# A change to a kernel

A Trainium2 kernel in raw Bass. Each change is traced through the code before it is run; then its result is given, and at the end why.

## The inputs

From the reference program:

~~~python
kernel_name = 'mk_adj_ffn_d1_adj_r2_1599d5'
~~~

The reference program's inputs, by name, type and shape:

~~~text
x: float32 [8, 1024, 128]
adj: float32 [8, 1024, 1024]
L0_gnn_epsilon: float32 []
L0_gnn_W1: float32 [128, 512]
L0_gnn_b1: float32 [512]
L0_gnn_rms_weight: float32 [512]
L0_gnn_W2: float32 [512, 128]
L0_gnn_b2: float32 [128]
L0_ffn_Wg: float32 [8, 128]
L0_ffn_bg: float32 [8]
L0_ffn_W1: float32 [8, 512, 128]
L0_ffn_b1: float32 [8, 512]
L0_ffn_W2: float32 [8, 128, 512]
L0_ffn_b2: float32 [8, 128]
~~~

## The kernel

This version passes the check below. Parts that the changes do not touch are left out, as marked.

~~~python
from contextlib import ExitStack
import numpy as np
import concourse.bass as bass
from concourse import mybir
FP32 = mybir.dt.float32
BF16 = mybir.dt.bfloat16
I32 = mybir.dt.int32
ALU = mybir.AluOpType
ACT = mybir.ActivationFunctionType
AX = mybir.AxisListType
P = 128
def build(nc, x, adj, eps, W1, b1, rms_w, W2, b2, Wg, bg, F1, fb1, F2, fb2, out):
    B, N, D = x.shape
    H = W1.shape[1]
    E = Wg.shape[0]
    TOK = B * N
    NT = TOK // P
    TPB = N // P
    GT = 4
    GTOK = GT * P
    NG = NT // GT
    GPB = TPB // GT
    assert GPB == 2
    HC = H // P
    TILE = 256
    J = TILE // P
    NTILE = (2 * TOK + E * (TILE - 1)) // TILE
    MAXT = TOK // TILE
    R = TOK + TILE
    SPARE = NTILE - 2 * TOK // TILE
    ROW = D + 1
    NOWHERE = 1.0e6
    CW1, CB1, CW2, CB2 = 0, H, H + HC, H + HC + H
    WROW = CB2 + D
    BIG = 3.0e38
    slots = nc.dram_tensor("slots", [E * R + SPARE * TILE, ROW], FP32, kind="Internal").ap()
    pairs_out = nc.dram_tensor("pairs_out", [2 * TOK, D], FP32, kind="Internal").ap()
    ctx = ExitStack()
    with ctx:
        def sb(name, shape, dt=FP32):
            return ctx.enter_context(nc.sbuf_tensor(name, shape, dt))
        def sem(name):
            return ctx.enter_context(nc.semaphore(name))
        x_all = sb("x_all", [P, NT, D])
        adj_in = [sb(f"adj_in{i}", [P, GT, N]) for i in range(2)]
        adjT = sb("adjT", [P, 4, GTOK])
        xn = sb("xn", [P, TPB, D])
        aggT = [sb(f"aggT{i}", [P, GTOK]) for i in range(2)]
        hb = sb("hb", [P, GT, H])
        hn = sb("hn", [P, GT, H])
        siluT = sb("siluT", [P, HC, GTOK])
        rows = [sb(f"rows{i}", [P, 2, GT, ROW]) for i in range(2)]
        xn2T = sb("xn2T", [P, GTOK])
        weights = sb("weights", [P, E, WROW])
# ... lines 55 to 57 left out
        b2s = sb("b2s", [P, D])
        bgs = sb("bgs", [P, E])
        epss = sb("epss", [P, 1])
        NS = HC + E * HC + E
        small = sb("small", [NS, D])
        smallT = sb("smallT", [P, NS])
        rmsT, fb1T, WgT = smallT[:, 0:HC], smallT[:, HC:HC + E * HC], smallT[:, HC + E * HC:NS]
        ident = sb("ident", [P, P])
# ... lines 66 to 72 left out
        place_id = sb("place_id", [P, 2, NT])
        pad_rows = sb("pad_rows", [P, J, ROW])
        ss = sb("ss", [P, GT])
        rms_var = sb("rms_var", [P, GT])
        rms_rstd = sb("rms_rstd", [P, GT])
        st1 = sb("st1", [P, TPB, 6])
        mv1 = sb("mv1", [P, TPB, 2])
        ve1 = sb("ve1", [P, TPB])
        rstd1 = sb("rstd1", [P, TPB])
        st2 = sb("st2", [P, GT, 6])
        mv2 = sb("mv2", [P, GT, 2])
        ve2 = sb("ve2", [P, GT])
        rstd2 = sb("rstd2", [P, GT])
# ... lines 86 to 96 left out
        dest = [sb(f"dest{i}", [P, 2, GT], I32) for i in range(2)]
# ... lines 98 to 124 left out
        def bank(name):
            return ctx.enter_context(nc.psum_tensor(name, [P, 512], FP32))
# ... lines 127 to 129 left out
        ps_y = bank("ps_y")
        ps_x = bank("ps_x")
        ps_g = bank("ps_g")
        s_x0 = sem("x0_in")
        s_xr = sem("x_rest_in")
        s_adj = [sem(f"adj_in_sem{i}") for i in range(2)]
        s_const = sem("const_in")
        s_F1 = sem("F1_in")
        s_F2 = sem("F2_in")
        s_fb2 = sem("fb2_in")
        s_ident = sem("ident_ready")
        s_made = sem("constants_made")
        s_smallT = sem("small_transposed")
        s_smallc = sem("small_copied")
        s_epsid = sem("eps_ident_ready")
        s_epsadd = sem("eps_added")
# ... lines 146 to 152 left out
        s_hb = sem("hb_ready")
        s_ss = sem("squares_summed")
        s_rms = sem("rms_rstd_ready")
        s_hn = sem("hn_ready")
        s_hT = sem("hn_transposed")
# ... lines 158 to 160 left out
        s_xb = sem("x_plus_b2_ready")
# ... lines 162 to 164 left out
        s_rs2 = sem("ln2_rstd_ready")
        s_row1 = sem("rows_first_ready")
        s_row2 = sem("rows_second_ready")
        s_xT = sem("xn2_transposed")
        s_xTc = sem("xn2T_ready")
        s_gate = sem("gate_done")
        s_both = sem("choices_ready")
        s_rank = sem("ranks_done")
        s_base = sem("base_updated")
        s_dest = sem("dest_ready")
        s_scat = [sem(f"rows_scattered{i}") for i in range(2)]
        s_dve = sem("dve_order")
        s_act = sem("act_order")
        s_pool = sem("pool_order")
        s_turn = sem("pool_turns")
        s_spare = sem("spare_rows_filled")
        s_tails = sem("tails_filled")
        s_table = sem("table_ready")
        s_wT = sem("weights_transposed")
        s_wTa = sem("weights_copied_act")
        s_wTd = sem("weights_copied_dve")
        s_fb1c = sem("fb1_copied")
        s_slot = [sem(f"slot_in{i}") for i in range(4)]
        s_wcur = [sem(f"wcur_in{i}") for i in range(4)]
# ... lines 189 to 205 left out
        def wait(eng, s, v):
            if not (isinstance(v, int) and v <= 0):
                eng.wait_ge(s, v)
        class Order:
            def __init__(self, eng, s, links):
                self.eng, self.s, self.links, self.base, self.k = eng, s, links, 0, 0
            def step(self, base):
                self.base, self.k = base, 0
            def link(self, ins):
                self.k += 1
                ins.then_inc(self.s, 1)
                self.eng.wait_ge(self.s, self.base + self.k)
            def end(self):
                assert self.k <= self.links, self.k
                if self.k < self.links:
                    self.eng.sem_inc(self.s, self.links - self.k)
        def first_part(eng, step, last):
            def peeled(g):
                step(g, g % 2, g // 2)
            for g in range(4):
                peeled(g)
            with eng.Fori(2, B - 1) as b:
                for par in range(2):
                    step(b * 2 + par, par, b)
            for g in range(NG - 2, last + 1):
                peeled(g)
        def has(g, lag):
            return not isinstance(g, int) or 0 <= g - lag < NG
        LOOPED = (NTILE - 4) // 4
        def second_part(eng, step, lag):
            for t in range(4):
                step(t, t)
            with eng.Fori(1, 1 + LOOPED) as i:
                for k in range(4):
                    step(i * 4 + k, k)
            for t in range(4 + 4 * LOOPED, NTILE + lag):
                step(t, t % 4)
        def live(t, lag):
            return not isinstance(t, int) or 0 <= t - lag < NTILE
        def turn(t, k, n):
            return (t - k % n) // n if isinstance(t, int) else None
        block = ctx.enter_context(nc.Block())
        @block.sync
        def _(sp):
            sp.dma_start(x_all[:, 0:TPB, :], x_t[:, 0:TPB, :]).then_inc(s_x0, 16)
            sp.dma_start(adj_in[0][:, :, :], adj_g[0]).then_inc(s_adj[0], 16)
            sp.dma_start(adj_in[1][:, :, :], adj_g[1]).then_inc(s_adj[1], 16)
            sp.dma_start(x_all[:, TPB:NT, :], x_t[:, TPB:NT, :]).then_inc(s_xr, 16)
            with sp.Fori(1, B) as b:
                for par in range(2):
                    sp.wait_ge(s_tp, b * (2 * TPB) + (par - 1) * TPB)
                    sp.dma_start(adj_in[par][:, :, :],
                                 adj_g[bass.ds(b * 2 + par, 1)].rearrange("o p t m -> (o p) t m")
                                 ).then_inc(s_adj[par], 16)
            sp.wait_ge(s_tp, TPB * (NG - 1))
            sp.dma_start(F1raw, F1.rearrange("e (c p) d -> p (e c) d", p=P)).then_inc(s_F1, 16)
            sp.wait_ge(s_tp, TPB * NG)
            sp.dma_start(F2raw, F2.rearrange("e d h -> d e h")).then_inc(s_F2, 16)
            sp.wait_ge(s_table, 1)
            for e in range(E):
                row = sp.value_load(tail[0:1, e:e + 1], min_val=e * R, max_val=e * R + TOK)
                sp.dma_start(slots[bass.ds(row, TILE), :].rearrange("(p j) c -> p j c", j=J),
                             pad_rows[:, :, :]).then_inc(s_tails, 16)
            sp.wait_ge(s_tails, 16 * E)
            sp.wait_ge(s_spare, 16 * SPARE)
            sp.wait_ge(s_scat[0], 16 * GT * NG)
            sp.wait_ge(s_scat[1], 16 * GT * NG)
            sp.wait_ge(s_wTa, E)
            sp.wait_ge(s_wTd, E)
            sp.wait_ge(s_fb1c, 1)
            sp.wait_ge(s_fb2, 16)
            def load(t, k):
                expert = sp.value_load(table[0:1, 0, bass.ds(t, 1)], min_val=0, max_val=E - 1)
                first = sp.value_load(table[0:1, 1, bass.ds(t, 1)], min_val=0,
                                      max_val=E * R + (SPARE - 1) * TILE)
                wait(sp, s_eT, t - 3)
                wait(sp, s_goes, t - 3)
                sp.dma_start(slot[k][:, :, :], slots[bass.ds(first, TILE), :]
                             .rearrange("(p j) c -> p j c", j=J)).then_inc(s_slot[k], 16)
                wait(sp, s_l2, t - 3)
                wait(sp, s_ye, t - 3)
                sp.dma_start(wcur[k],
                             weights[:, bass.ds(expert, 1), :].rearrange("p o w -> p (o w)")
                             ).then_inc(s_wcur[k], 16)
            second_part(sp, load, 0)
            for b in range(B):
                if b == 0:
                    for k in range(4):
                        n = (NTILE + 3 - k) // 4
                        sp.wait_ge(s_ysc[k], 16 * J * n)
                if b >= 2:
                    sp.wait_ge(s_out, b - 1)
                for c in range(2):
                    sp.dma_start(Yin[b % 2][:, c, :, :], y_t[:, c, b * TPB:(b + 1) * TPB, :]).then_inc(s_yin[b % 2], 16)
        @block.tensor
        def _(pe):
            pe.wait_ge(s_const, 16 * 10)
            pe.wait_ge(s_ident, 1)
            pe.transpose(ps_g[:, 0:NS], small[:, :], ident[0:NS, 0:NS]).then_inc(s_smallT, 1)
            def step(g, par, b):
                def T(m):
                    if m == 0:
                        pe.wait_ge(s_epsadd, 4 * g + 4)
                    wait(pe, s_evD if m % 2 else s_evA, 4 * g + m // 2)
                    for j in range(GT):
                        ins = pe.transpose(ps_t[m % 2][:, j * P:(j + 1) * P],
                                           adj_in[par][:, j, m * P:(m + 1) * P], ident[:, :])
                    ins.then_inc(s_tp, 1)
                def M(m):
                    if m == 0:
                        if par == 0:
                            pe.wait_ge(s_xn, b + 1)
                        wait(pe, s_agg, g)
                    pe.wait_ge(s_evD if m % 2 else s_evA, 4 * g + m // 2 + 1)
                    pe.matmul(ps_agg[:, :], xn[:, m, :], adjT[:, m % 4, :],
                              start=(m == 0), stop=(m == TPB - 1)).then_inc(s_mm, 1)
                def tm(m):
                    if has(g, 0):
                        T(m)
                        if m >= 1:
                            M(m - 1)
                tm(0)
                tm(1)
                tm(2)
                if has(g, 2):
                    q = g - 2
                    pe.wait_ge(s_row1, q + 1)
                    for j in range(GT):
                        ins = pe.transpose(ps_x[:, j * P:(j + 1) * P], rows[par][:, 0, j, 0:D], ident[:, :])
                    ins.then_inc(s_xT, 1)
                if has(g, 1):
                    q = g - 1
                    pe.wait_ge(s_agg, q + 1)
                    for j in range(GT):
                        if j < 2:
                            wait(pe, s_silu, 4 * q - 1 + j)
                        else:
                            pe.wait_ge(s_hb, 4 * q + j - 1)
                        pe.matmul(ps_h[j % 2][:, :], aggT[1 - par][:, j * P:(j + 1) * P], W1s[:, :],
                                  start=True, stop=True).then_inc(s_h, 1)
                tm(3)
                if has(g, 2):
                    q = g - 2
                    pe.wait_ge(s_xTc, q + 1)
                    if isinstance(q, int) and q == 0:
                        pe.wait_ge(s_smallc, 1)
                    wait(pe, s_base, q)
                    for j in range(GT):
                        ins = pe.matmul(ps_g[:, j * E:(j + 1) * E], xn2T[:, j * P:(j + 1) * P], WgT,
                                        start=True, stop=True)
                    ins.then_inc(s_gate, 1)
                tm(4)
                tm(5)
                if has(g, 1):
                    q = g - 1
                    pe.wait_ge(s_hn, q + 1)
                    for c in range(HC):
                        if c >= 2:
                            pe.wait_ge(s_silu, 4 * q + c - 1)
                        for j in range(GT):
                            ins = pe.transpose(ps_h[c % 2][:, j * P:(j + 1) * P],
                                               hn[:, j, c * P:(c + 1) * P], ident[:, :])
                        ins.then_inc(s_hT, 1)
                tm(6)
                if has(g, 2):
                    q = g - 2
# ... lines 372 to 379 left out
                    ins.then_inc(s_rank, 1)
                tm(7)
                if has(g, 1):
                    q = g - 1
                    pe.wait_ge(s_silu, 4 * q + 4)
                    wait(pe, s_x1, q)
                    for j in range(GT):
                        for c in range(HC):
                            ins = pe.matmul(ps_y[:, j * P:(j + 1) * P], siluT[:, c, j * P:(j + 1) * P],
                                            W2s[:, c, :], start=(c == 0), stop=(c == HC - 1))
                    ins.then_inc(s_y, 1)
                if has(g, 0):
                    M(TPB - 1)
            first_part(pe, step, NG + 1)
            pe.wait_ge(s_F1, 16)
            pe.wait_ge(s_F2, 16)
            for e in range(E):
                if e == 0:
                    pe.wait_ge(s_evA, 4 * NG)
                    pe.wait_ge(s_evD, 4 * NG)
                wait(pe, s_wTa, e)
                for c in range(HC):
                    ins = pe.transpose(ps_t[0][:, c * P:(c + 1) * P], F1raw[:, e * HC + c, :], ident[:, :])
                ins.then_inc(s_wT, 1)
                wait(pe, s_wTd, e)
                for c in range(HC):
                    ins = pe.transpose(ps_t[1][:, c * P:(c + 1) * P], F2raw[:, e, c * P:(c + 1) * P], ident[:, :])
                ins.then_inc(s_wT, 1)
# ... lines 408 to 410 left out
            def tile(t, k):
                if live(t, 0):
                    pe.wait_ge(s_slot[k], 16 * (t // 4 + 1) if isinstance(t, int) else t * 4 + (16 - 4 * k))
                    wait(pe, s_eTc, t - 1)
                    for j in range(J):
                        ins = pe.transpose(ps_e[k % 2][:, j * P:(j + 1) * P], slot[k][:, j, 0:D], ident[:, :])
                    ins.then_inc(s_eT, 1)
                if live(t, 1):
# ... lines 419 to 422 left out
                    for c in range(HC):
                        wait(pe, s_reluD if c % 2 else s_reluA, 2 * (u - 1) + c // 2 + 1)
                        pe.matmul(ps_1[c][:, 0:TILE], wcur[ku][:, CW1 + c * P:CW1 + (c + 1) * P],
                                  xeT[ku % 2][:, :], start=True, stop=True).then_inc(s_l1, 1)
                if live(t, 2):
                    u, ku = t - 2, (k - 2) % 4
# ... lines 429 to 431 left out
                    for j in range(J):
                        for c in range(HC):
                            ins = pe.matmul(ps_2[ku % 2][:, j * P:(j + 1) * P], hT[ku % 2][:, c, j * P:(j + 1) * P],
                                            wcur[ku][:, CW2 + c * D:CW2 + (c + 1) * D],
                                            start=(c == 0), stop=(c == HC - 1))
                    ins.then_inc(s_l2, 1)
            second_part(pe, tile, 2)
        @block.scalar
        def _(act):
            act.dma_start(small[0:HC, :], rms_w.rearrange("(c p) -> c p", p=P)).then_inc(s_const, 16)
            act.dma_start(small[HC:HC + E * HC, :], fb1.rearrange("e (c p) -> (e c) p", p=P)).then_inc(s_const, 16)
            act.dma_start(small[HC + E * HC:NS, :], Wg[:, :]).then_inc(s_const, 16)
            act.dma_start(epss[:, :], eps.to_broadcast([P, 1])).then_inc(s_const, 16)
            act.dma_start(W1s[:, :], W1[:, :]).then_inc(s_const, 16)
            act.dma_start(b1s[:, :], b1[None, :].to_broadcast([P, H])).then_inc(s_const, 16)
            act.dma_start(b2s[:, :], b2[None, :].to_broadcast([P, D])).then_inc(s_const, 16)
            act.dma_start(bgs[:, :], bg[None, :].to_broadcast([P, E])).then_inc(s_const, 16)
            act.dma_start(W2s[:, 0:2, :], W2[0:H // 2, :].rearrange("(c p) d -> p c d", p=P)).then_inc(s_const, 16)
            act.dma_start(W2s[:, 2:4, :], W2[H // 2:H, :].rearrange("(c p) d -> p c d", p=P)).then_inc(s_const, 16)
            act.dma_start(weights[:, :, CB2:CB2 + D], fb2[None, :, :].to_broadcast([P, E, D])).then_inc(s_fb2, 16)
            def step(g, par, b):
                def evac(m):
                    if has(g, 0):
                        act.wait_ge(s_tp, TPB * g + m + 1)
                        wait(act, s_mm, TPB * g + m - 3)
                        act.activation(adjT[:, m % 4, :], ps_t[m % 2][:, :], ACT.Copy).then_inc(s_evA, 1)
                evac(0)
                evac(2)
                if has(g, 2):
                    q = g - 2
                    act.wait_ge(s_xT, q + 1)
                    wait(act, s_gate, q)
                    act.activation(xn2T[:, :], ps_x[:, :], ACT.Copy).then_inc(s_xTc, 1)
                    act.wait_ge(s_row1, q + 1)
                    act.activation(rows[par][:, 1, :, 0:D], rows[par][:, 0, :, 0:D], ACT.Copy).then_inc(s_row2, 1)
                if has(g, 1):
                    q = g - 1
                    wait(act, s_rms, q)
                    wait(act, s_hT, 4 * q)
                    for j in range(GT):
                        act.wait_ge(s_hb, 4 * q + j + 1)
                        act.activation(hn[:, j, :], hb[:, j, :], ACT.Square,
                                       accum_out=ss[:, j:j + 1]).then_inc(s_ss, 1)
                evac(4)
                if has(g, 1):
                    q = g - 1
                    wait(act, s_y, q)
                    for c in range(HC):
                        act.wait_ge(s_hT, 4 * q + c + 1)
                        act.activation(siluT[:, c, :], ps_h[c % 2][:, :], ACT.Silu,
                                       scale=rmsT[:, c:c + 1]).then_inc(s_silu, 1)
                evac(6)
            act.wait_ge(s_smallc, 1)
            act.activation(weights[:, :, CB1:CB1 + HC], fb1T.rearrange("p (e c) -> p e c", c=HC),
                           ACT.Copy).then_inc(s_fb1c, 1)
            first_part(act, step, NG + 1)
            for e in range(E):
                act.wait_ge(s_wT, 2 * e + 1)
                act.activation(weights[:, e, CW1:CW1 + H], ps_t[0][:, :], ACT.Copy).then_inc(s_wTa, 1)
            ps_1 = [ps_agg, ps_h[0], ps_h[1], ps_x]
            def tile(t, k):
                if live(t, 1):
                    u, ku = t - 1, (k - 1) % 4
                    for c in (0, 2):
                        act.wait_ge(s_l1, 4 * u + c + 1)
                        wait(act, s_l2, u - 1)
                        act.activation(hT[ku % 2][:, c, :], ps_1[c][:, 0:TILE], ACT.Relu,
                                       bias=wcur[ku][:, CB1 + c:CB1 + c + 1]).then_inc(s_reluA, 1)
            second_part(act, tile, 1)
            act.wait_ge(s_base, NG)
            act.activation(prob[:, 1, :], gap[:, :], ACT.Exp).then_inc(s_exp, 1)
            for b in range(B):
                act.wait_ge(s_out, b + 1)
                act.dma_start(out_t[:, b * TPB:(b + 1) * TPB, :],
                              x_all[:, b * TPB:(b + 1) * TPB, :]).then_inc(s_stored, 16)
            act.wait_ge(s_stored, 16 * B)
        @block.gpsimd
        def _(pool):
# ... lines 510 to 522 left out
            pool.iota(place_id[:, :, :], [[TOK, 2], [P, NT]], base=0, channel_multiplier=1,
                      allow_small_or_imprecise_dtypes=True)
            pool.iota(falling[:, :, :], [[0, GT], [-1, E]], base=E, channel_multiplier=0,
                      allow_small_or_imprecise_dtypes=True)
            pool.iota(base0[:, :], [[R, E]], base=0, channel_multiplier=0, allow_small_or_imprecise_dtypes=True)
            pool.iota(step_k[:, :, :], [[0, E], [TILE, MAXT]], base=0, channel_multiplier=0,
                      allow_small_or_imprecise_dtypes=True)
            pool.iota(t_idx[:, :, :], [[1, NTILE], [0, E]], base=0, channel_multiplier=0,
                      allow_small_or_imprecise_dtypes=True)
            pool.iota(upto[:, :, :], [[1, E], [-1, E]], base=0, channel_multiplier=0,
                      allow_small_or_imprecise_dtypes=True)
            order.link(pool.memset(pad_rows[:, :, D:D + 1], NOWHERE))
            pool.memset(both_pad := both[:, GT:GT + 1, :], 0.0).then_inc(s_made, 1)
            pool.wait_ge(s_const, 16 * 10)
            order.link(pool.tensor_scalar(eps_ident[:, :], ident[:, :], epss[:, 0:1], 1.0, ALU.mult, ALU.mult))
            for n in range(SPARE):
                r = E * R + n * TILE
                pool.dma_start(slots[r:r + TILE, :].rearrange("(p j) c -> p j c", j=J),
                               pad_rows[:, :, :]).then_inc(s_spare, 16)
            def inv_sqrt(square_, eps_, scratch, result, n, s_done):
                order.link(pool.tensor_tensor(scratch, square_, eps_[:, 0:n], ALU.add))
                pool.tensor_tensor(result, scratch, minus_half[:, 0:n], ALU.pow).then_inc(s_done, 1)
            def add_eps(g, par, b):
                pool.wait_ge(s_adj[par], 16 * b + 16)
                for j in range(GT):
                    col = (par * GT + j) * P
                    pool.tensor_tensor(adj_in[par][:, j, col:col + P], adj_in[par][:, j, col:col + P],
                                       eps_ident[:, :], ALU.add).then_inc(s_epsadd, 1)
            def x_plus_b2(b):
                xv = x_all[:, bass.ds(b * TPB, TPB), :] if not isinstance(b, int) else x_all[:, b * TPB:(b + 1) * TPB, :]
                pool.tensor_tensor(xv, xv, b2s[:, None, :].broadcast_to([P, TPB, D]), ALU.add).then_inc(s_xb, 1)
            pool.wait_ge(s_mv1, 1)
            inv_sqrt(mv1[:, :, 1], ln_eps, ve1[:, :], rstd1[:, :], TPB, s_rs1)
            add_eps(0, 0, 0)
            order.end()
            def step(g, par, b):
                order.step((g + 1) * 4)
                if has(g, 3):
                    pool.wait_ge(s_dest, g - 2)
                    pool.wait_ge(s_row2, g - 2)
                if has(g, 1):
                    q = g - 1
                    pool.wait_ge(s_ss, 4 * q + 4)
                    wait(pool, s_hn, q)
                    inv_sqrt(ss[:, :], rms_eps, rms_var[:, :], rms_rstd[:, :], GT, s_rms)
                if has(g, -1):
                    add_eps(g + 1, 1 - par, b + par)
                if par == 0 and has(g, 0):
                    pool.wait_ge(s_xn, b + 1)
                    pool.sem_inc(s_turn, 1)
                    x_plus_b2(b)
                if has(g, 3):
                    for c in range(2):
                        for j in range(GT):
                            pool.indirect_dma_start(
                                out=slots, out_offset=bass.IndirectOffsetOnAxis(ap=dest[1 - par][:, c, j:j + 1], axis=0),
                                in_=rows[1 - par][:, c, j, :], in_offset=None,
                                bounds_check=E * R - 1, oob_is_err=True).then_inc(s_scat[1 - par], 16)
                if par == 1 and has(g, -1):
                    pool.wait_ge(s_mv1, b + 2)
                    inv_sqrt(mv1[:, :, 1], ln_eps, ve1[:, :], rstd1[:, :], TPB, s_rs1)
                if has(g, 1):
                    q = g - 1
                    pool.wait_ge(s_mv2, q + 1)
                    wait(pool, s_row1, q)
                    inv_sqrt(mv2[:, :, 1], ln_eps, ve2[:, :], rstd2[:, :], GT, s_rs2)
                order.end()
            first_part(pool, step, NG + 2)
            def scatter(t, k):
                if live(t, 2):
                    u, ku = t - 2, (k - 2) % 4
                    pool.wait_ge(s_ye, u + 1)
                    pool.sem_inc(s_turn, 1)
                    for j in range(J):
                        pool.indirect_dma_start(
                            out=pairs_out, out_offset=bass.IndirectOffsetOnAxis(ap=goes[ku][:, j:j + 1], axis=0),
                            in_=ye[ku][:, j, :], in_offset=None,
                            bounds_check=2 * TOK - 1, oob_is_err=False).then_inc(s_ysc[ku], 16)
            second_part(pool, scatter, 2)
        @block.vector
        def _(dve):
            order = Order(dve, s_dve, 21)
            order.step(0)
            def ln1_stats(b):
                for j in range(TPB):
                    t = b * TPB + j
                    src = x_all[:, t, :] if isinstance(b, int) else x_all[:, bass.ds(t, 1), :].rearrange("p o d -> p (o d)")
                    ins = dve.bn_stats(st1[:, j, :], src)
                order.link(ins)
                wait(dve, s_rs1, b)
            def ln1_aggregate(b):
                for j in range(TPB):
                    ins = dve.bn_aggr(mv1[:, j, :], st1[:, j, :])
                ins.then_inc(s_mv1, 1)
            def ln1_norm(b):
                dve.wait_ge(s_rs1, b + 1)
                for j in range(TPB):
                    t = b * TPB + j
                    src = x_all[:, t, :] if isinstance(b, int) else x_all[:, bass.ds(t, 1), :].rearrange("p o d -> p (o d)")
                    ins = dve.tensor_scalar(xn[:, j, :], src, mv1[:, j, 0:1], rstd1[:, j:j + 1],
                                            ALU.subtract, ALU.mult)
                ins.then_inc(s_xn, 1)
            dve.wait_ge(s_x0, 16)
            ln1_stats(0)
            ln1_aggregate(0)
            dve.wait_ge(s_made, 1)
            dve.tensor_copy(base[:, :], base0[:, :])
            dve.tensor_scalar(upto[:, :, :], upto[:, :, :], 0.0, None, ALU.is_ge)
            dve.wait_ge(s_smallT, 1)
            dve.tensor_copy(smallT[:, :], ps_g[:, 0:NS]).then_inc(s_smallc, 1)
            ln1_norm(0)
            order.end()
            def step(g, par, b):
                order.step((g + 1) * 21)
                def evac(m):
                    if has(g, 0):
                        dve.wait_ge(s_tp, TPB * g + m + 1)
                        wait(dve, s_mm, TPB * g + m - 3)
                        dve.tensor_copy(adjT[:, m % 4, :], ps_t[m % 2][:, :]).then_inc(s_evD, 1)
                evac(1)
                if has(g, 1):
                    q = g - 1
                    for j in range(GT):
                        dve.wait_ge(s_h, 4 * q + j + 1)
                        dve.tensor_tensor(hb[:, j, :], ps_h[j % 2][:, :], b1s[:, :], ALU.add).then_inc(s_hb, 1)
                evac(3)
                if has(g, 1):
# ... lines 650 to 652 left out
                    for j in range(GT):
                        ins = dve.tensor_scalar(hn[:, j, :], hb[:, j, :], rms_rstd[:, j:j + 1], float(H) ** 0.5,
                                                ALU.mult, ALU.mult)
                    ins.then_inc(s_hn, 1)
                evac(5)
                if has(g, 2):
                    q = g - 2
                    dve.wait_ge(s_gate, q + 1)
                    order.link(dve.tensor_tensor(score[:, :, :], ps_g[:, 0:GT * E].rearrange("p (t e) -> p t e", e=E),
                                                 bgs[:, None, :].broadcast_to([P, GT, E]), ALU.add))
# ... lines 663 to 685 left out
                if has(g, 2):
                    q = g - 2
                    dve.wait_ge(s_rank, q + 1)
                    order.link(dve.tensor_tensor(place[:, :, :], ps_g[:, 0:GT * E].rearrange("p (t e) -> p t e", e=E),
                                                 base[:, None, :].broadcast_to([P, GT, E]), ALU.add))
                    dve.tensor_tensor(base[:, :], base[:, :], ps_g[:, GT * E:(GT + 1) * E], ALU.add).then_inc(s_base, 1)
                    order.link(dve.tensor_tensor(picked[:, :, :, :], onehot[:, :, :, :],
                                                 place[:, None, :, :].broadcast_to([P, 2, GT, E]), ALU.mult))
                    wait(dve, s_scat[par], (q // 2) * 128 if isinstance(q, int) else (q - par) * 64)
                    with nc.allow_low_precision(reason="sums of whole numbers below 2**24, one of them not zero"):
                        dve.tensor_reduce(dest[par][:, :, :].rearrange("p c t -> p (c t)"),
# ... lines 697 to 709 left out
                if has(g, 0):
                    dve.wait_ge(s_mm, TPB * g + TPB)
                    wait(dve, s_h, 4 * (g - 1))
                    dve.tensor_copy(aggT[par][:, :], ps_agg[:, :]).then_inc(s_agg, 1)
                if par == 1 and has(g, -1):
                    ln1_norm(b + 1)
                if has(g, 1):
                    q = g - 1
                    def tok(j):
                        t = q * GT + j
                        return x_all[:, t, :] if isinstance(q, int) else x_all[:, bass.ds(t, 1), :].rearrange("p o d -> p (o d)")
                    for j in range(GT):
                        ins = dve.bn_stats(st2[:, j, :], tok(j))
                    order.link(ins)
                    wait(dve, s_scat[1 - par], (q // 2) * 128 if isinstance(q, int) else (q - (1 - par)) * 64)
                    pv = place_id[:, :, q * GT:(q + 1) * GT] if isinstance(q, int) else place_id[:, :, bass.ds(q * GT, GT)]
                    dve.tensor_copy(rows[1 - par][:, :, :, D], pv)
                    for j in range(GT):
                        ins = dve.bn_aggr(mv2[:, j, :], st2[:, j, :])
                    ins.then_inc(s_mv2, 1)
                    dve.wait_ge(s_rs2, q + 1)
                    for j in range(GT):
                        ins = dve.tensor_scalar(rows[1 - par][:, 0, j, 0:D], tok(j), mv2[:, j, 0:1], rstd2[:, j:j + 1],
                                                ALU.subtract, ALU.mult)
                    ins.then_inc(s_row1, 1)
                order.end()
            first_part(dve, step, NG + 1)
            order.step((NG + 3) * 21)
            dve.wait_ge(s_base, NG)
            dve.tensor_copy(tail[:, :], base[0:1, :])
            order.link(dve.tensor_tensor(t_cnt[:, :], base[0:1, :], base0[0:1, :], ALU.subtract))
            order.link(dve.tensor_tensor(t_gt[:, :, :], t_cnt[:, :, None].broadcast_to([1, E, MAXT]), step_k[:, :, :], ALU.is_gt))
            order.link(dve.tensor_reduce(t_nt[:, :], t_gt[:, :, :], AX.X, ALU.add))
            order.link(dve.tensor_tensor(t_m[:, :, :], t_nt[:, None, :].broadcast_to([1, E, E]), upto[:, :, :], ALU.mult))
            order.link(dve.tensor_reduce(t_end[:, :], t_m[:, :, :], AX.X, ALU.add))
            order.link(dve.tensor_tensor(t_ge[:, :, :], t_idx[:, :, :], t_end[:, None, :].broadcast_to([1, NTILE, E]), ALU.is_ge))
            order.link(dve.tensor_tensor(t_gn[:, :, :], t_ge[:, :, :], t_nt[:, None, :].broadcast_to([1, NTILE, E]), ALU.mult))
            dve.tensor_reduce(t_e[:, :], t_ge[:, :, :], AX.X, ALU.add)
# ... lines 748 to 750 left out
            dve.scalar_tensor_tensor(table[:, 1, :], t_e[:, :], float(R), t_o[:, :], ALU.mult, ALU.add)
            dve.tensor_scalar(table[:, 0, :], t_e[:, :], float(E - 1), None, ALU.min).then_inc(s_table, 1)
            order.end()
            for e in range(E):
                dve.wait_ge(s_wT, 2 * e + 2)
                dve.tensor_copy(weights[:, e, CW2:CW2 + H], ps_t[1][:, :]).then_inc(s_wTd, 1)
            ps_e = [ps_t[0], ps_t[1]]
            ps_1 = [ps_agg, ps_h[0], ps_h[1], ps_x]
            ps_2 = [ps_y, ps_g]
            def tile(t, k):
                if live(t, 0):
                    dve.wait_ge(s_eT, t + 1)
                    wait(dve, s_ysc[k], (t // 4) * 16 * J if isinstance(t, int) else (t - k) * (4 * J))
                    dve.tensor_copy(goes[k][:, :], slot[k][:, :, D]).then_inc(s_goes, 1)
                    wait(dve, s_l1, 4 * (t - 1))
                    dve.tensor_copy(xeT[k % 2][:, :], ps_e[k % 2][:, 0:TILE]).then_inc(s_eTc, 1)
                if live(t, 1):
                    u, ku = t - 1, (k - 1) % 4
# ... lines 769 to 774 left out
                if live(t, 2):
                    u, ku = t - 2, (k - 2) % 4
                    dve.wait_ge(s_l2, u + 1)
                    wait(dve, s_ysc[ku], (u // 4) * 16 * J if isinstance(u, int) else (u - ku) * (4 * J))
                    dve.tensor_tensor(ye[ku][:, :, :], ps_2[ku % 2][:, 0:TILE].rearrange("p (j d) -> p j d", d=D),
                                      wcur[ku][:, None, CB2:CB2 + D].broadcast_to([P, J, D]), ALU.add).then_inc(s_ye, 1)
            second_part(dve, tile, 2)
            order.step((NG + 4) * 21)
# ... lines 783 to 796 left out
_INS = ["x", "adj", "L0_gnn_epsilon", "L0_gnn_W1", "L0_gnn_b1", "L0_gnn_rms_weight", "L0_gnn_W2", "L0_gnn_b2",
        "L0_ffn_Wg", "L0_ffn_bg", "L0_ffn_W1", "L0_ffn_b1", "L0_ffn_W2", "L0_ffn_b2"]
def kernel(**inputs):
# ... lines 800 to 803 left out
    for name in _INS:
# ... lines 805 to 808 left out
        args.append(nc.dram_tensor(f"in_{name}", a.shape, mybir.dt.from_np(a.dtype), kind="ExternalInput").ap())
    shape = inputs["x"].shape
    args.append(nc.dram_tensor("out_0", shape, FP32, kind="ExternalOutput").ap())
# ... lines 812 to 815 left out
~~~

## The check

Each version is built for the chip and then run in the instruction-level simulator with its race detector on. The run must end, and the outputs must be finite and agree with the reference within bounds. A version can fail by a data race, a semaphore race, a deadlock, NaN or inf, wrong values, a read of memory that it has not written, or a refusal by the build. The simulator fills memory that was never written with NaN and refuses most reads of bytes that still belong to an earlier tile. The race detector takes semaphore waits and drains, with what follows from them, as order. Queue order serves between TensorE's matmuls and transposes, except in the row-tile case below; on another engine it does not order a compute instruction's write after an earlier compute instruction's read, whatever the distance. It also counts as data races, when nothing orders them, two engines on one PSUM bank and 32-partition quadrant, reads included; two matmuls from different row tiles of one tiling mode into one bank and quadrant; and two Pool instructions in which different Q7 cores both read or both write the same 16 partitions, the cores being counted from each operand's start partition. A wait on an engine's compute instruction covers its earlier compute instructions. Most reads of SBUF or PSUM bytes last written under another tensor's name are refused, padding included.

## Change 1, to the kernel above

~~~diff
--- before.py
+++ after.py
@@ -134,6 +134,7 @@
         s_xr = sem("x_rest_in")
         s_adj = [sem(f"adj_in_sem{i}") for i in range(2)]
         s_const = sem("const_in")
+        s_eps = sem("eps_in")
         s_F1 = sem("F1_in")
         s_F2 = sem("F2_in")
         s_fb2 = sem("fb2_in")
@@ -177,6 +178,7 @@
         s_act = sem("act_order")
         s_pool = sem("pool_order")
         s_turn = sem("pool_turns")
+        s_turn_dve = sem("dve_turns")
         s_spare = sem("spare_rows_filled")
         s_tails = sem("tails_filled")
         s_table = sem("table_ready")
@@ -247,9 +249,11 @@
         block = ctx.enter_context(nc.Block())
         @block.sync
         def _(sp):
+            sp.dma_start(epss[:, :], eps.to_broadcast([P, 1])).then_inc(s_eps, 16)
             sp.dma_start(x_all[:, 0:TPB, :], x_t[:, 0:TPB, :]).then_inc(s_x0, 16)
             sp.dma_start(adj_in[0][:, :, :], adj_g[0]).then_inc(s_adj[0], 16)
             sp.dma_start(adj_in[1][:, :, :], adj_g[1]).then_inc(s_adj[1], 16)
+            sp.wait_ge(s_const, 16 * 9)
             sp.dma_start(x_all[:, TPB:NT, :], x_t[:, TPB:NT, :]).then_inc(s_xr, 16)
             with sp.Fori(1, B) as b:
                 for par in range(2):
@@ -299,9 +303,7 @@
                     sp.dma_start(Yin[b % 2][:, c, :, :], y_t[:, c, b * TPB:(b + 1) * TPB, :]).then_inc(s_yin[b % 2], 16)
         @block.tensor
         def _(pe):
-            pe.wait_ge(s_const, 16 * 10)
             pe.wait_ge(s_ident, 1)
-            pe.transpose(ps_g[:, 0:NS], small[:, :], ident[0:NS, 0:NS]).then_inc(s_smallT, 1)
             def step(g, par, b):
                 def T(m):
                     if m == 0:
@@ -327,12 +329,6 @@
                 tm(0)
                 tm(1)
                 tm(2)
-                if has(g, 2):
-                    q = g - 2
-                    pe.wait_ge(s_row1, q + 1)
-                    for j in range(GT):
-                        ins = pe.transpose(ps_x[:, j * P:(j + 1) * P], rows[par][:, 0, j, 0:D], ident[:, :])
-                    ins.then_inc(s_xT, 1)
                 if has(g, 1):
                     q = g - 1
                     pe.wait_ge(s_agg, q + 1)
@@ -346,6 +342,13 @@
                 tm(3)
                 if has(g, 2):
                     q = g - 2
+                    pe.wait_ge(s_row1, q + 1)
+                    for j in range(GT):
+                        ins = pe.transpose(ps_x[:, j * P:(j + 1) * P], rows[par][:, 0, j, 0:D], ident[:, :])
+                    ins.then_inc(s_xT, 1)
+                tm(4)
+                if has(g, 2):
+                    q = g - 2
                     pe.wait_ge(s_xTc, q + 1)
                     if isinstance(q, int) and q == 0:
                         pe.wait_ge(s_smallc, 1)
@@ -354,7 +357,6 @@
                         ins = pe.matmul(ps_g[:, j * E:(j + 1) * E], xn2T[:, j * P:(j + 1) * P], WgT,
                                         start=True, stop=True)
                     ins.then_inc(s_gate, 1)
-                tm(4)
                 tm(5)
                 if has(g, 1):
                     q = g - 1
@@ -390,6 +392,9 @@
                     ins.then_inc(s_y, 1)
                 if has(g, 0):
                     M(TPB - 1)
+                if isinstance(g, int) and g == 0:
+                    pe.wait_ge(s_const, 16 * 9)
+                    pe.transpose(ps_g[:, 0:NS], small[:, :], ident[0:NS, 0:NS]).then_inc(s_smallT, 1)
             first_part(pe, step, NG + 1)
             pe.wait_ge(s_F1, 16)
             pe.wait_ge(s_F2, 16)
@@ -438,10 +443,10 @@
             second_part(pe, tile, 2)
         @block.scalar
         def _(act):
+            act.wait_ge(s_adj[0], 16)
             act.dma_start(small[0:HC, :], rms_w.rearrange("(c p) -> c p", p=P)).then_inc(s_const, 16)
             act.dma_start(small[HC:HC + E * HC, :], fb1.rearrange("e (c p) -> (e c) p", p=P)).then_inc(s_const, 16)
             act.dma_start(small[HC + E * HC:NS, :], Wg[:, :]).then_inc(s_const, 16)
-            act.dma_start(epss[:, :], eps.to_broadcast([P, 1])).then_inc(s_const, 16)
             act.dma_start(W1s[:, :], W1[:, :]).then_inc(s_const, 16)
             act.dma_start(b1s[:, :], b1[None, :].to_broadcast([P, H])).then_inc(s_const, 16)
             act.dma_start(b2s[:, :], b2[None, :].to_broadcast([P, D])).then_inc(s_const, 16)
@@ -457,6 +462,14 @@
                         act.activation(adjT[:, m % 4, :], ps_t[m % 2][:, :], ACT.Copy).then_inc(s_evA, 1)
                 evac(0)
                 evac(2)
+                if has(g, 1):
+                    q = g - 1
+                    wait(act, s_rms, q)
+                    wait(act, s_hT, 4 * q)
+                    for j in range(GT):
+                        act.wait_ge(s_hb, 4 * q + j + 1)
+                        act.activation(hn[:, j, :], hb[:, j, :], ACT.Square,
+                                       accum_out=ss[:, j:j + 1]).then_inc(s_ss, 1)
                 if has(g, 2):
                     q = g - 2
                     act.wait_ge(s_xT, q + 1)
@@ -464,15 +477,11 @@
                     act.activation(xn2T[:, :], ps_x[:, :], ACT.Copy).then_inc(s_xTc, 1)
                     act.wait_ge(s_row1, q + 1)
                     act.activation(rows[par][:, 1, :, 0:D], rows[par][:, 0, :, 0:D], ACT.Copy).then_inc(s_row2, 1)
-                if has(g, 1):
-                    q = g - 1
-                    wait(act, s_rms, q)
-                    wait(act, s_hT, 4 * q)
-                    for j in range(GT):
-                        act.wait_ge(s_hb, 4 * q + j + 1)
-                        act.activation(hn[:, j, :], hb[:, j, :], ACT.Square,
-                                       accum_out=ss[:, j:j + 1]).then_inc(s_ss, 1)
                 evac(4)
+                if isinstance(g, int) and g == 1:
+                    act.wait_ge(s_smallc, 1)
+                    act.activation(weights[:, :, CB1:CB1 + HC], fb1T.rearrange("p (e c) -> p e c", c=HC),
+                                   ACT.Copy).then_inc(s_fb1c, 1)
                 if has(g, 1):
                     q = g - 1
                     wait(act, s_y, q)
@@ -481,9 +490,6 @@
                         act.activation(siluT[:, c, :], ps_h[c % 2][:, :], ACT.Silu,
                                        scale=rmsT[:, c:c + 1]).then_inc(s_silu, 1)
                 evac(6)
-            act.wait_ge(s_smallc, 1)
-            act.activation(weights[:, :, CB1:CB1 + HC], fb1T.rearrange("p (e c) -> p e c", c=HC),
-                           ACT.Copy).then_inc(s_fb1c, 1)
             first_part(act, step, NG + 1)
             for e in range(E):
                 act.wait_ge(s_wT, 2 * e + 1)
@@ -533,12 +539,8 @@
                       allow_small_or_imprecise_dtypes=True)
             order.link(pool.memset(pad_rows[:, :, D:D + 1], NOWHERE))
             pool.memset(both_pad := both[:, GT:GT + 1, :], 0.0).then_inc(s_made, 1)
-            pool.wait_ge(s_const, 16 * 10)
+            pool.wait_ge(s_eps, 16)
             order.link(pool.tensor_scalar(eps_ident[:, :], ident[:, :], epss[:, 0:1], 1.0, ALU.mult, ALU.mult))
-            for n in range(SPARE):
-                r = E * R + n * TILE
-                pool.dma_start(slots[r:r + TILE, :].rearrange("(p j) c -> p j c", j=J),
-                               pad_rows[:, :, :]).then_inc(s_spare, 16)
             def inv_sqrt(square_, eps_, scratch, result, n, s_done):
                 order.link(pool.tensor_tensor(scratch, square_, eps_[:, 0:n], ALU.add))
                 pool.tensor_tensor(result, scratch, minus_half[:, 0:n], ALU.pow).then_inc(s_done, 1)
@@ -555,6 +557,16 @@
             inv_sqrt(mv1[:, :, 1], ln_eps, ve1[:, :], rstd1[:, :], TPB, s_rs1)
             add_eps(0, 0, 0)
             order.end()
+            for n in range(SPARE):
+                r = E * R + n * TILE
+                pool.dma_start(slots[r:r + TILE, :].rearrange("(p j) c -> p j c", j=J),
+                               pad_rows[:, :, :]).then_inc(s_spare, 16)
+            def scatter_rows(g, par, c):
+                for j in range(GT):
+                    pool.indirect_dma_start(
+                        out=slots, out_offset=bass.IndirectOffsetOnAxis(ap=dest[1 - par][:, c, j:j + 1], axis=0),
+                        in_=rows[1 - par][:, c, j, :], in_offset=None,
+                        bounds_check=E * R - 1, oob_is_err=True).then_inc(s_scat[1 - par], 16)
             def step(g, par, b):
                 order.step((g + 1) * 4)
                 if has(g, 3):
@@ -567,17 +579,14 @@
                     inv_sqrt(ss[:, :], rms_eps, rms_var[:, :], rms_rstd[:, :], GT, s_rms)
                 if has(g, -1):
                     add_eps(g + 1, 1 - par, b + par)
+                if isinstance(g, int) and g == 0:
+                    pool.wait_ge(s_const, 16 * 9)
                 if par == 0 and has(g, 0):
                     pool.wait_ge(s_xn, b + 1)
                     pool.sem_inc(s_turn, 1)
                     x_plus_b2(b)
                 if has(g, 3):
-                    for c in range(2):
-                        for j in range(GT):
-                            pool.indirect_dma_start(
-                                out=slots, out_offset=bass.IndirectOffsetOnAxis(ap=dest[1 - par][:, c, j:j + 1], axis=0),
-                                in_=rows[1 - par][:, c, j, :], in_offset=None,
-                                bounds_check=E * R - 1, oob_is_err=True).then_inc(s_scat[1 - par], 16)
+                    scatter_rows(g, par, 0)
                 if par == 1 and has(g, -1):
                     pool.wait_ge(s_mv1, b + 2)
                     inv_sqrt(mv1[:, :, 1], ln_eps, ve1[:, :], rstd1[:, :], TPB, s_rs1)
@@ -586,6 +595,8 @@
                     pool.wait_ge(s_mv2, q + 1)
                     wait(pool, s_row1, q)
                     inv_sqrt(mv2[:, :, 1], ln_eps, ve2[:, :], rstd2[:, :], GT, s_rs2)
+                if has(g, 3):
+                    scatter_rows(g, par, 1)
                 order.end()
             first_part(pool, step, NG + 2)
             def scatter(t, k):
@@ -603,11 +614,11 @@
         def _(dve):
             order = Order(dve, s_dve, 21)
             order.step(0)
+            def token_tile(t):
+                return x_all[:, t, :] if isinstance(t, int) else x_all[:, bass.ds(t, 1), :].rearrange("p o d -> p (o d)")
             def ln1_stats(b):
                 for j in range(TPB):
-                    t = b * TPB + j
-                    src = x_all[:, t, :] if isinstance(b, int) else x_all[:, bass.ds(t, 1), :].rearrange("p o d -> p (o d)")
-                    ins = dve.bn_stats(st1[:, j, :], src)
+                    ins = dve.bn_stats(st1[:, j, :], token_tile(b * TPB + j))
                 order.link(ins)
                 wait(dve, s_rs1, b)
             def ln1_aggregate(b):
@@ -617,9 +628,7 @@
             def ln1_norm(b):
                 dve.wait_ge(s_rs1, b + 1)
                 for j in range(TPB):
-                    t = b * TPB + j
-                    src = x_all[:, t, :] if isinstance(b, int) else x_all[:, bass.ds(t, 1), :].rearrange("p o d -> p (o d)")
-                    ins = dve.tensor_scalar(xn[:, j, :], src, mv1[:, j, 0:1], rstd1[:, j:j + 1],
+                    ins = dve.tensor_scalar(xn[:, j, :], token_tile(b * TPB + j), mv1[:, j, 0:1], rstd1[:, j:j + 1],
                                             ALU.subtract, ALU.mult)
                 ins.then_inc(s_xn, 1)
             dve.wait_ge(s_x0, 16)
@@ -628,8 +637,6 @@
             dve.wait_ge(s_made, 1)
             dve.tensor_copy(base[:, :], base0[:, :])
             dve.tensor_scalar(upto[:, :, :], upto[:, :, :], 0.0, None, ALU.is_ge)
-            dve.wait_ge(s_smallT, 1)
-            dve.tensor_copy(smallT[:, :], ps_g[:, 0:NS]).then_inc(s_smallc, 1)
             ln1_norm(0)
             order.end()
             def step(g, par, b):
@@ -640,6 +647,16 @@
                         wait(dve, s_mm, TPB * g + m - 3)
                         dve.tensor_copy(adjT[:, m % 4, :], ps_t[m % 2][:, :]).then_inc(s_evD, 1)
                 evac(1)
+                if has(g, 2):
+                    q = g - 2
+                    wait(dve, s_scat[par], (q // 2) * 128 if isinstance(q, int) else (q - par) * 64)
+                    pv = place_id[:, :, q * GT:(q + 1) * GT] if isinstance(q, int) else place_id[:, :, bass.ds(q * GT, GT)]
+                    dve.tensor_copy(rows[par][:, :, :, D], pv)
+                    dve.wait_ge(s_rs2, q + 1)
+                    for j in range(GT):
+                        ins = dve.tensor_scalar(rows[par][:, 0, j, 0:D], token_tile(q * GT + j), mv2[:, j, 0:1],
+                                                rstd2[:, j:j + 1], ALU.subtract, ALU.mult)
+                    ins.then_inc(s_row1, 1)
                 if has(g, 1):
                     q = g - 1
                     for j in range(GT):
@@ -713,25 +730,18 @@
                     dve.tensor_copy(aggT[par][:, :], ps_agg[:, :]).then_inc(s_agg, 1)
                 if par == 1 and has(g, -1):
                     ln1_norm(b + 1)
-                if has(g, 1):
-                    q = g - 1
-                    def tok(j):
-                        t = q * GT + j
-                        return x_all[:, t, :] if isinstance(q, int) else x_all[:, bass.ds(t, 1), :].rearrange("p o d -> p (o d)")
-                    for j in range(GT):
-                        ins = dve.bn_stats(st2[:, j, :], tok(j))
+                if isinstance(g, int) and g == 0:
+                    dve.wait_ge(s_smallT, 1)
+                    dve.tensor_copy(smallT[:, :], ps_g[:, 0:NS]).then_inc(s_smallc, 1)
+                if has(g, 1):
+                    q = g - 1
+                    for j in range(GT):
+                        ins = dve.bn_stats(st2[:, j, :], token_tile(q * GT + j))
                     order.link(ins)
-                    wait(dve, s_scat[1 - par], (q // 2) * 128 if isinstance(q, int) else (q - (1 - par)) * 64)
-                    pv = place_id[:, :, q * GT:(q + 1) * GT] if isinstance(q, int) else place_id[:, :, bass.ds(q * GT, GT)]
-                    dve.tensor_copy(rows[1 - par][:, :, :, D], pv)
+                    dve.sem_inc(s_turn_dve, 1)
                     for j in range(GT):
                         ins = dve.bn_aggr(mv2[:, j, :], st2[:, j, :])
                     ins.then_inc(s_mv2, 1)
-                    dve.wait_ge(s_rs2, q + 1)
-                    for j in range(GT):
-                        ins = dve.tensor_scalar(rows[1 - par][:, 0, j, 0:D], tok(j), mv2[:, j, 0:1], rstd2[:, j:j + 1],
-                                                ALU.subtract, ALU.mult)
-                    ins.then_inc(s_row1, 1)
                 order.end()
             first_part(dve, step, NG + 1)
             order.step((NG + 3) * 21)
~~~

### Trace

1. Hunks in order.
- Semaphores `s_eps` and `s_turn_dve` are added.
- SP: `epss` loads first on `s_eps`; `wait_ge(s_const, 16 * 9)` stands before the rest of `x_all`.
- PE: the opening `s_const` wait and the `small` transpose into `ps_g` move to the end of step 0. The `ps_x` transposes move after `tm(3)`, the gate matmuls after `tm(4)`.
- ACT: `s_adj[0]` wait first, no `epss` load, squares before `xn2T`/row2, `fb1` copy in step 1.
- Pool: waits `s_eps`; spare fills come after `order.end()`; `s_const` wait in step 0; the scatter splits around `inv_sqrt`.
- DVE: `token_tile` helper; `smallT` copy moves to the end of step 0; row normalisation for q moves from step q+1 to step q+2, with `rows[par]`; `s_turn_dve` increment.

2. Counts. ACT now issues rms_w, fb1, Wg, W1, b1, b2, bg and two W2 halves on `s_const`: 9 DMAs, 144, equal to every `16 * 9`. `s_eps` gets one DMA, 16. The Trainium skill on DMA says only the full count proves landing; all these waits are for the full total.

3. Can start-up lock? SP issues `epss`, x0, adj0 and adj1 before it waits on `s_const`. ACT needs only adj0, already issued. Can ACT's wait for `s_adj[0]` 16 be met by another increment? The next one comes at b=1, par=0, after SP passed `s_const` 144, which follows ACT's wait. So it is ordered.

4. Who reads constants without the old wait?
- `W1s`: PE in step 1, after its wait at the end of step 0. `W2s` the same.
- `b1s`: DVE in step 1, after `s_smallT` and `s_h`. `bgs`: step 2.
- `b2s`: Pool in `x_plus_b2(0)`, placed after `pool.wait_ge(s_const, 16 * 9)`.
- `epss`: Pool after `s_eps`.
- `rmsT`, `fb1T`: ACT in step 1 after `s_smallc`, ahead of the Silu loop.
- `WgT`: PE at g=2, an int, so `s_smallc` is waited.
All are covered.

5. Step 0 order. PE ends with M(7), then `s_const`, then the transpose into `ps_g`. DVE does its evacuations, waits `s_mm` 8, copies `aggT`, then waits `s_smallT` 1. ACT's step 0 needs only `s_tp`/`s_mm`. Pool adds eps for group 1, waits for const and `s_xn` 1, which DVE gave before step 0. No cycle. The next printed PE write of `ps_g` is the g=2 gate behind `s_smallc`, so PE and DVE do not meet in that bank. The guards `isinstance(g, int) and g == 0` and `g == 1` select peeled steps 0 and 1 only.

6. Deadlock in a middle step, g=6. PE: T(0) to T(2) and M(0), M(1) need `s_agg` 6, evA 25 and evD 25; DVE's `evac(1)` comes first, so evD 25 arrives. The h matmuls need `s_agg` 6, from step 5, and for j=2 `s_hb` 21.
DVE before hb waits `s_scat[0]` (4-0)*64 = 256 and `s_rs2` 5. Pool supplies `s_rs2` 5 in step 5, after `s_mv2` 5 from DVE step 5 and `s_row1` 4, also from DVE step 5. It then issues half c=1 of group 2, completing 256 (groups 0 and 2, 128 each). None of these waits on PE's step-6 h matmuls.
Then hb flows, the squares run, tm(3) uses evD 25 and evA 26, and `ps_x` waits `s_row1` 5, already issued on DVE before hb. T(4) precedes the gate wait `s_xTc` 5. M(3) within tm(4) needs evD 26 from `evac(3)`, after hb, whose `s_h` increments came before. ACT does squares (s_hb 24), xn2T, row2, then `evac(4)` with `s_tp` 53, given by T(4). tm(5) M(4) needs evA 27 from it. Then `s_hn` 6 needs Pool's `s_rms`, fed by `s_ss` 24. The chain moves.

7. First and last trips. g=1: no rows work; DVE makes `mv2` for group 0. g=2: `s_scat` wait is 0, `s_rs2` 1 comes from Pool step 1. That Pool step also waits `s_mv1` 2; the DVE lines for the stats of b+1 are left out and unchanged. Last: g=NG+1 normalises group NG-1; Pool's step NG+2 scatters it, and `first_part` reaches both.

8. Does the longer life of `mv2` and `rstd2` break? DVE step g reads them for g-2, and rewrites `mv2` for g-1 at the end of the same step. Queue order does not order that write after the read, but `order.link(ins)` on the `st2` stats stands between, and its wait covers the earlier reads. Pool's read of old `mv2` is covered by DVE's wait `s_rs2` g-1. Pool rewrites `rstd2` after `wait(pool, s_row1, q)` with q=g-1: count g-1 includes group g-2, the last reader. `st2`: the prior `bn_aggr` is before `s_mv2`, then `s_rs2`, waited earlier in step g. `ve2`: the `rms_var` link in each Pool step covers the earlier pow. Closed.

9. Is `rows[par]` free? Its last user is group g-4: PE transposes and the ACT copy precede row2 and the gate, and both scatter halves precede the full `s_scat` count. Column D is written after that same wait, and `s_row1` on the last tensor_scalar covers it for ACT and PE. ACT's write of half 1 follows `s_row1`. Pool's scatter waits `s_row2` g-2 and `s_dest` g-2 at the step's start, valid for both halves.

10. Do `x_all` tiles change before the late read? Group g-2 lies in an earlier block than the one `x_plus_b2` handles at an even g; at an odd g no such add is issued, and the one from g-1 touched block (g-1)/2, while g-2 is in the block before. The residual write that uses `ps_y` is left out; its group lag in the printed neighbours is g-1, which is another group's tiles.

11. ACT reorder: `hn` squares still wait `s_rms` q and `s_hT` 4q; `xn2T` still waits `s_gate` q. PE overwriting `ps_x` follows its previous-step wait on `s_xTc`. The `fb1` columns of `weights` do not overlap the `fb2` DMA's.

12. Spare fills: the `pad_rows` memset was linked, so its column D is ordered before the DMAs; they still reach `s_spare` and SP's `16 * SPARE` wait. Links: Pool keeps its counts, at most 4; DVE's stats link stays where it was in its step, so 21 holds. `s_turn_dve` has no wait, so nothing can be met wrongly. No new operand form appears, and no memory is added.

13. Weighing. No fault was found. The riskiest access is the end-of-step write of `mv2` after the moved row normalisation, closed by `order.link(ins)` after the `st2` stats; next is the `rstd2` rewrite, closed by `wait(pool, s_row1, q)`. What stays open is in the left-out DVE lines and possible buffer aliases. The forecast is a pass.

Verdict before the run: it passes the check (chance of passing: 88 in 100).

### Result

The version passed the check.

## Why change 1 passed

A near version failed with a data race:

~~~text
RaceCondition: Single-core race (core 0)
READ(b2s) without proper synchronization with prior op WRITE(b2s) that updates const_in to 96, but this READ only waited on const_in >= 0. The prior op is SDMA packets on HWDGE queue of Activation (qActDynamicHW) engines 0,1,2,3,4,5,6,7,8,9,10,11,12,13,14,15 (#5 on engine 0).
Prior Instruction I-2097 : ACT DMACopy out=[dt.float32@b2s_set:[[128, 128], [1, 128]]] in=[dt.float32@in_L0_gnn_b2_set:[[0, 128], [1, 128]]] queue=qActDynamicHW mode=Copy oob_is_err=True cce_op=AluOpType.bypass single_packet=False ant_dge_precooked=True  update:S[const_in]+=16
[cut]
~~~

From that version to this one:

~~~diff
--- before.py
+++ after.py
@@ -580,4 +580,6 @@
                 if has(g, -1):
                     add_eps(g + 1, 1 - par, b + par)
+                if isinstance(g, int) and g == 0:
+                    pool.wait_ge(s_const, 16 * 9)
                 if par == 0 and has(g, 0):
                     pool.wait_ge(s_xn, b + 1)
~~~

The easiest place to break is Pool's first read of `b2s`. The old `pool.wait_ge(s_const, 16 * 10)` stood before all of Pool's steps and covered `x_plus_b2(0)`. The change replaces it with `pool.wait_ge(s_eps, 16)`, which covers only `epss`. No other printed wait before the add covers `b2s`: `pool.wait_ge(s_xn, b + 1)` is met by DVE's first normalisation, which needs `s_x0` and Pool's `s_rs1` (given after the `s_eps` wait) but no load counted on `s_const`, and the waits in `add_eps` count only the `adj` loads.

The near version lacks exactly `if isinstance(g, int) and g == 0: pool.wait_ge(s_const, 16 * 9)`. Its message names the `b2s` DMA, which brings `const_in` to 96 as sixth of nine loads, and a read that "only waited on const_in >= 0". The printed part of the message does not name the reader, but the repair adds only a Pool wait, directly before the first `x_plus_b2`, the only printed instruction that reads `b2s`.

The rule is in the message and the check: a read must be ordered after the DMA's write, here by a wait. The Trainium skill's DMA page adds that completion is not FIFO per issuing engine, so a count shared by DMAs in flight together is sure only at its full total. Here that is 9 × 16 = 144, which the added line awaits. Steps after 0 need no repeat, since Pool has already passed it. The other readers of the nine loads stand behind PE's and DVE's waits at the end of step 0, on ACT through `s_smallc`.

On a chip. No chip run of this version is shown, and a pass in the simulator leaves that open.

The trace in hindsight. The forecast was right. Step 4 decided it: it lists `b2s` as read by Pool in `x_plus_b2(0)` after the new `s_const` wait, the exact line the near version lacks. Step 2 supplies the nine loads and 144. Step 13 ranks the `mv2` and `rstd2` rewrites as riskiest instead; the near run shows that the `b2s` wait carried a real race, while no run here removes the lines that protect `mv2` or `rstd2`. Steps 7 and 10 leaned on left-out DVE lines (the stats of block b+1 and the residual write). The pass settles both for the simulator: no deadlock and no race was found there.

To carry over. To carry over: when an early wait on a shared load semaphore is narrowed or moved, list every later read of each buffer it covered, on that engine and on the engines that rely on its later signals, and find before the first one on each engine a wait for the full new total, its own or one passed on through such a signal.
